# A change to a kernel

A Trainium2 kernel in raw Bass for eight cores. Each change is traced through the code before it is run; then its result is given, and at the end why.

## The inputs

From the reference program:

~~~python
kernel_name = 'mk_hybrid_d1_jaxref_1024_0c121e'
~~~

The reference program's inputs, by name, type and shape, before any split over the cores:

~~~text
L0_attn_a_x: float32 [8, 4096, 1024]
L0_attn_a_Wq: float32 [2048, 1024]
L0_attn_a_Wkv_down: float32 [64, 1024]
L0_attn_a_Wk_up: float32 [2048, 64]
L0_attn_a_Wv_up: float32 [2048, 64]
L0_attn_a_Wo: float32 [1024, 2048]
L0_attn_b_W_A: float32 [1024, 1024]
L0_attn_b_W_B: float32 [1024, 1024]
L0_attn_b_W_C: float32 [1024, 1024]
L0_ffn_signatures_raw: float32 [64, 1024]
L0_ffn_knot_values: float32 [8]
L0_ffn_temperature: float32 [1]
L0_ffn_compress_w1: float32 [1024, 256]
L0_ffn_compress_b1: float32 [256]
L0_ffn_compress_w2: float32 [256, 2]
L0_ffn_compress_b2: float32 [2]
L0_ffn_spline_w1: float32 [64, 2, 16]
L0_ffn_spline_b1: float32 [64, 16]
L0_ffn_spline_w2: float32 [64, 16, 1]
L0_ffn_spline_b2: float32 [64, 1]
L0_ffn_directions: float32 [64, 1024]
L0_ffn_norm_gamma: float32 [1024]
L0_ffn_norm_beta: float32 [1024]
L0_ffn_output_scale: float32 [1]
~~~

## The kernel

This version passes the check below. Parts that the changes do not touch are left out, as marked.

~~~python
import numpy as np
from contextlib import ExitStack
import concourse.bass as bass
import concourse.mybir as mybir
from concourse.bass_utils import run_bass_kernel_spmd
F32 = mybir.dt.float32
BF16 = mybir.dt.bfloat16
AF = mybir.ActivationFunctionType
ALU = mybir.AluOpType
AX = mybir.AxisListType
T = 4096
D = 1024
# ... lines 13 to 26 left out
def build_nc():
    nc = bass.Bass("TRN2", target_bir_lowering=False)
    I = {}
    def inp(name, shape, dt=F32):
        I[name] = nc.dram_tensor(name, shape, dt, kind="ExternalInput").ap()
# ... lines 32 to 44 left out
    xout = nc.dram_tensor("xout", [T, D], F32, kind="ExternalOutput").ap()
    xres = nc.dram_tensor("xres", [T, D], F32, kind="Internal").ap()
# ... lines 47 to 53 left out
    with ExitStack() as stack:
# ... lines 55 to 58 left out
        idn_b = sbt("idn_b", [128, 128], BF16)
# ... lines 60 to 81 left out
        mhalfv = sbt("mhalfv", [128, 2])
# ... lines 83 to 92 left out
        s1A, ssA, m2A, veA, rsA, nbA = [sbt(f"lnA{i}", [128, 2]) for i in range(6)]
        s1B, ssB, m2B, veB, rsB, muB = [sbt(f"lnB{i}", [128, 2]) for i in range(6)]
        s1C, ssC, m2C, veC, rsC, nbC = [sbt(f"lnC{i}", [128, 2]) for i in range(6)]
        cps = sbt("cps", [128, 4])
        cpt = sbt("cpt", [128, 4])
# ... lines 98 to 109 left out
        ohT = sbt("ohT", [64, 256], BF16)
        hm1 = sbt("hm1", [128, 32])
        hm2 = sbt("hm2", [128, 32])
        mgs = sbt("mgs", [128, 4])
        mag = sbt("mag", [128, 2])
        BIG1 = sbt("BIG1", [128, 32768], BF16)
        BIG2 = sbt("BIG2", [128, 32768], BF16)
        WA = sbt("WA", [128, 16384], BF16)
        SCR = sbt("SCR", [128, 6144])
        SCB = sbt("SCB", [128, 8192], BF16)
        psA = pst("psA", [128, 2048])
# ... lines 121 to 123 left out
        S = {n: stack.enter_context(nc.semaphore(n)) for n in SEMS}
# ... lines 125 to 228 left out
        OTp = BIG2[:, 4 * T:8 * T]
# ... lines 230 to 577 left out
        def pe_item(t, x, q):
# ... lines 579 to 607 left out
            else:
# ... lines 609 to 614 left out
                if r < 16:
                    hh, mc = divmod(r, 8)
# ... lines 617 to 721 left out
        def dve_item(v, x):
# ... lines 723 to 726 left out
            elif kind == "s":
# ... lines 728 to 731 left out
                if h:
                    v.wait_ge(S["fb_v"], x + 1)
                    v.scalar_tensor_tensor(JK[jn(a) % 2], VB, 1.0, VB, ALU.mult, ALU.mult,
                                           accum_out=spv[:, w:w + 1]).then_inc(S["sp_j"], 1)
# ... lines 736 to 740 left out
            else:
# ... lines 742 to 744 left out
                if r < 16:
                    hh, mc = divmod(r, 8)
                    dst = lev_out(l)[1][:, mc * 1024 + hh * 512:mc * 1024 + (hh + 1) * 512]
# ... lines 748 to 757 left out
        def dve_spec_dot(v, i, c):
# ... lines 759 to 761 left out
            v.scalar_tensor_tensor(JK[q % 2], WSP[w][:, c * 1024:(c + 1) * 1024], 1.0, VB, ALU.mult, ALU.mult,
                                   accum_out=uf[w][:, c:c + 1]).then_inc(S["sp_j"], 1)
        def dve_spec_u(v, i):
# ... lines 765 to 771 left out
            else:
                v.wait_ge(S[f"sp_u{w}"], NIT - 1)
                ubv = ub[w].rearrange("p (c m) -> p c m", c=8)[:, :, 0]
                v.scalar_tensor_tensor(uf[w][:, 0:8], ubv, 1.0, ubv, ALU.mult, ALU.mult,
                                       accum_out=spv[:, 4 + w:5 + w]).then_inc(S["sp_uu"], 1)
# ... lines 777 to 821 left out
        NG = 16
# ... lines 823 to 828 left out
        scs = SCBf[:, 3592:3736]
# ... lines 830 to 839 left out
        hsb = [WA[:, 11264:13312], WA[:, 13312:15360]]
# ... lines 841 to 845 left out
        R_c = SCR.bitcast(BF16)[:, 0:8192]
# ... lines 847 to 852 stand in the diff
        MI_b = psB_b[:, 0:1024]
# ... lines 854 to 856 left out
        def rs_tile(q, t):
            z = (2 * q + t) % SLOTS
            return SCR[:, z * 1024:(z + 1) * 1024]
# ... lines 860 to 866 left out
        def xnt(q, t):
            o = (2 * q + t) % 4 * 1024
            return XNB[:, o:o + 1024]
        def tr_bank(app, g, t, third):
            return TB[t]
        def sp_tail(y, app):
            src, dst = (I["x"], xres) if app == 0 else (xres, xout)
# ... lines 874 to 881 left out
            def store(g):
                q = app * NG + g
                for t in range(2):
                    y.wait_ge(S["z_v"], 4 * q + 2 * t + 2)
                    y.dma_start(out=dst[g * 256 + t * 128:g * 256 + (t + 1) * 128, :], in_=rs_tile(q, t)
                                ).then_inc(rs_sem(q, t, "st"), 16)
            if app == 0:
                y.wait_ge(S["pw_st"], 80)
                y.wait_ge(S["fb_p"], XU_LAST + 1)
# ... lines 891 to 897 stand in the diff
                if app == 0 and g == 2:
# ... lines 899 to 904 left out
        def pe_scores(t, app, g):
            q = app * NG + g
            if g == 0:
                t.wait_ge(S["cw_ld"], 16)
# ... lines 909 to 914 stand in the diff
                                   sigsT[:, fc * 72:(fc + 1) * 72], start=(fc == 0), stop=(fc == 7))
            ins.then_inc(S["sc_p"], 1)
# ... lines 917 to 924 stand in the diff
                                   xnT[:, fc * 256:(fc + 1) * 256], start=(fc == 0), stop=(fc == 7))
            ins.then_inc(S["cw_p"], 1)
# ... lines 927 to 933 stand in the diff
                                   cw2_b[:, 2 * mc:2 * mc + 2], start=(mc == 0), stop=(mc == 1))
# ... lines 935 to 942 left out
        def pe_spl(t, app, g):
# ... lines 944 to 947 left out
            for a in range(2):
                ins = t.matmul(MI[:, 384 + a * 64:384 + (a + 1) * 64], ohT[0:64, a * 128:(a + 1) * 128], spl_b[0:64, 0:64],
                               start=True, stop=True)
            for a in range(2):
                ins = t.matmul(MI[:, 148 + a:149 + a], ohT[0:64, a * 128:(a + 1) * 128], spl_b[0:64, 64:65],
                               start=True, stop=True)
            ins.then_inc(S["pm_p"], 1)
# ... lines 955 to 971 stand in the diff
                    t.wait_ge(S["t3_a"], 2 * (g - 2) + a + 1)
                elif app == 1 and g == 0:
                    t.wait_ge(S["t3_a"], 2 * NG)
                if q:
                    t.wait_ge(S["tr_a"], 2 * (q - 1) + a + 1)
                for fc in range(8):
                    ins = t.transpose(TB[a][:, fc * 128:(fc + 1) * 128], xnt(q, a)[:, fc * 128:(fc + 1) * 128], idn_b[:])
                ins.then_inc(S["tr_p"], 1)
# ... lines 980 to 988 left out
        SQ_AT = square_places()
        def act_sq(s, kind, q, a, src, acc):
            n = SQ_AT[kind, q, a]
            if n:
                s.wait_ge(S["sq_a"], n)
            s.activation(JKT, src, AF.Square, accum_out=acc[:, a:a + 1]).then_inc(S["sq_a"], 1)
        def act_sq_x2(s, app, g, a):
            q = app * NG + g
            s.wait_ge(S["x2_v"], 2 * q + a + 1)
            act_sq(s, "a", q, a, rs_tile(q, a), ssA)
        def act_sq_y(s, app, g, a):
            q = app * NG + g
            s.wait_ge(S["y_v"], 2 * q + a + 1)
            act_sq(s, "b", q, a, xnt(q, a), ssB)
        def act_sq_x3(s, g, a):
            s.wait_ge(S["z_v"], 4 * g + 2 * a + 2)
            act_sq(s, "c", g, a, rs_tile(g, a), ssC)
        def act_gelu(s, app, g):
            q = app * NG + g
            s.wait_ge(S["cw_p"], q + 1)
            if q:
                s.wait_ge(S["cp_p"], q)
            for mc in range(2):
                s.activation(hge[:, mc * 256:(mc + 1) * 256], CWB[:, mc * 256:(mc + 1) * 256], AF.Gelu,
# ... lines 1013 to 1022 stand in the diff
        def act_tanh_c(s, app, g):
# ... lines 1024 to 1027 left out
            s.activation(cpt[:], cps[:], AF.Tanh).then_inc(S["tc_a"], 1)
        def act_apply_a(s, app, g):
            q = app * NG + g
# ... lines 1031 to 1037 stand in the diff
                             bias=nbA[:, a:a + 1]).then_inc(S["la_a"], 1)
        def act_tr2(s, app, g):
            q = app * NG + g
            if q:
                s.wait_ge(S["sc_p"], q)
                s.wait_ge(S["cw_p"], q)
# ... lines 1044 to 1052 stand in the diff
                g.wait_ge(S["la_a"], 2 * q + a + 1)
                g.dma_start(out=rs_tile(q, a), in_=I["bet"], accum_op=ALU.add).then_inc(rs_sem(q, a, "be"), 16)
        def dve_ln(v, sem, n, s1, ss, m2, ve):
            v.tensor_tensor(m2[:], s1[:], s1[:], ALU.mult).then_inc(S[sem], 1)
            v.wait_ge(S[sem], n + 1)
            v.scalar_tensor_tensor(ve[:], ss[:], float(D), m2[:], ALU.mult, ALU.subtract).then_inc(S[sem], 1)
            v.wait_ge(S[sem], n + 2)
            v.tensor_scalar(ve[:], ve[:], 1.0 / (D * D), 1e-5, ALU.mult, ALU.add).then_inc(S[sem], 1)
        def dve_x2(v, app, g, a):
            q = app * NG + g
            v.wait_ge(rs_sem(q, a, "ld"), rs_cnt(q, a))
            v.wait_ge(S["wo_p"], 2 * q + a + 1)
# ... lines 1065 to 1071 stand in the diff
            v.wait_ge(S["sq_a"], SQ_AT["a", q, 1] + 1)
            v.wait_ge(S["x2_v"], 2 * q + 2)
            if q:
                v.wait_ge(S["la_a"], 2 * q)
            dve_ln(v, "la_v", 4 * q, s1A, ssA, m2A, veA)
        def dve_nba(v, app, g):
# ... lines 1078 to 1089 stand in the diff
            if q:
                v.wait_ge(S["tc_a"], q)
            v.tensor_tensor(cps[:], MI[:, 144:148], cb2_t[:], ALU.add).then_inc(S["cp_v"], 1)
        RT = 20
        def dve_calib(v, n, src, dst):
            rv = S["rt_v"]
            u = pcs.rearrange("p (s j) -> p s j", j=8)
            v.scalar_tensor_tensor(u, src.unsqueeze(2).to_broadcast([128, 16, 8]), 3.5,
                                   cj_t[:].unsqueeze(1).to_broadcast([128, 16, 8]), ALU.mult, ALU.add).then_inc(rv, 1)
            v.wait_ge(rv, n + 1)
            v.tensor_scalar(pcs[:], pcs[:], 0.0, 1.0, ALU.max, ALU.min).then_inc(rv, 1)
            v.wait_ge(rv, n + 2)
            v.tensor_tensor(u, u, dkn[:].unsqueeze(1).to_broadcast([128, 16, 8]), ALU.mult).then_inc(rv, 1)
            v.wait_ge(rv, n + 3)
            v.reduce_sum(dst, u, axis=AX.X).then_inc(rv, 1)
        def dve_first(v, n, src, dst):
            rv = S["rt_v"]
# ... lines 1107 to 1109 left out
            v.wait_ge(rv, n)
            v.reduce_max(mxs[:, 0:2], s3, axis=AX.X).then_inc(rv, 1)
            v.wait_ge(rv, n + 1)
            v.tensor_tensor(e3, s3, mxs[:, 0:2].unsqueeze(2).to_broadcast([128, 2, 8]), ALU.is_ge).then_inc(rv, 1)
# ... lines 1114 to 1116 left out
            v.reduce_max(mxs[:, 2:4], e3, axis=AX.X).then_inc(rv, 1)
            v.wait_ge(rv, n + 4)
            v.tensor_tensor(d3, e3, mxs[:, 2:4].unsqueeze(2).to_broadcast([128, 2, 8]), ALU.is_ge).then_inc(rv, 1)
        def dve_route0(v, app, g):
            q = app * NG + g
            v.wait_ge(S["th_a"], q + 1)
            if q:
                v.wait_ge(S["rt_v"], RT * q)
                v.wait_ge(S["oo_v"], q)
            dve_calib(v, RT * q, tcc[:], gts[:])
        def dve_route1(v, app, g):
            dve_first(v, RT * (app * NG + g) + 4, gts, ohc)
        def dve_route2(v, app, g):
            q = app * NG + g
            rv = S["rt_v"]
            n = RT * q
            th3 = thr.rearrange("p (a s) -> p a s", a=2)
            v.wait_ge(rv, n + 9)
            for a in range(2):
                o4 = ohc[:, a * 8:(a + 1) * 8].unsqueeze(2).to_broadcast([128, 8, 8])
                ins = v.tensor_tensor(prd[:, a * 64:(a + 1) * 64].rearrange("p (c l) -> p c l", c=8),
                                      th3[:, a, :].rearrange("p (c l) -> p c l", c=8), o4, ALU.mult)
            ins.then_inc(rv, 1)
# ... lines 1140 to 1149 stand in the diff
                v.wait_ge(S["oh_p"], q)
            for a in range(2):
                ins = v.tensor_tensor(oh_b[:, a * 64:(a + 1) * 64].rearrange("p (c l) -> p c l", c=8),
                                      ohc[:, a * 8:(a + 1) * 8].unsqueeze(2).to_broadcast([128, 8, 8]),
                                      ohl[:, a * 8:(a + 1) * 8].unsqueeze(1).to_broadcast([128, 8, 8]), ALU.mult)
            ins.then_inc(S["oo_v"], 1)
        def dve_oht(v, app, g):
# ... lines 1157 to 1160 left out
            v.tensor_copy(ohT[0:64, :], MI_b[0:64, 512:768]).then_inc(S["oh_v"], 1)
        def dve_mag(v, app, g):
            q = app * NG + g
# ... lines 1164 to 1186 stand in the diff
            v.tensor_scalar(mag[:], mgs[:, 2:4], oscb[:], None, ALU.mult).then_inc(mv, 1)
        def dve_y(v, app, g, a):
            q = app * NG + g
# ... lines 1190 to 1236 stand in the diff
            o = (mc % 2) * 256
            return t.matmul(SB[mc // 2 % 2][:, o:o + 256], idn_b[:], bblk(i)[:, mc * 256:(mc + 1) * 256],
                            start=True, stop=last)
# ... lines 1240 to 1247 stand in the diff
                t.wait_ge(S["p1_a"], 4 * i + u - 1)
            for m in range(2):
                mc = 2 * u + m
                ins = pe_add_b(t, i, mc, i == 0)
# ... lines 1252 to 1257 left out
        def act_p1(s, i, u):
            dst = H0.rearrange("p (f n) -> p f n", n=257)[:, 2 * u:2 * u + 2, 1:257] if i == NG - 1 else \
                hbuf[i % 2][:, u * 512:(u + 1) * 512].rearrange("p (f n) -> p f n", f=2)
            s.wait_ge(S["p1_p"], 4 * i + u + 1)
            s.activation(dst, SB[u % 2].rearrange("p (f n) -> p f n", f=2), AF.Identity,
                         scale=isig[:, 0:1]).then_inc(S["p1_a"], 1)
        def pe_xb(t, g, u):
            if g == 0 and u == 0:
                t.wait_ge(S["wb_ld"], 16)
                t.wait_ge(S["sg_v"], 4)
            if u == 0:
                t.wait_ge(S["t3_a"], 2 * g + 2)
            if u < 2 and g:
                t.wait_ge(S["p1_a"], 4 * (g - 1) + u + 3)
            if u >= 2:
                t.wait_ge(S["xb_a"], 4 * g + u - 1)
            for m in range(2):
                mc = 2 * u + m
                for kc in range(8):
                    ins = t.matmul(SB[u % 2][:, m * 256:(m + 1) * 256], WBT[:, kc * 1024 + mc * 128:kc * 1024 + (mc + 1) * 128],
# ... lines 1278 to 1283 stand in the diff
                for fc in range(8):
                    ins = t.transpose(TB[a][:, fc * 128:(fc + 1) * 128],
                                      X3N[:, a * 1024 + fc * 128:a * 1024 + (fc + 1) * 128], idn_b[:])
                ins.then_inc(S["t3_p"], 1)
        def ok(g):
            return 0 <= g < NG
        def pe_tail0(t):
            pe_sigma_c(t)
# ... lines 1292 to 1330 stand in the diff
                s.wait_ge(S["t3_p"], 2 * g)
            for a in range(2):
                s.activation(X3N[:, a * 1024:(a + 1) * 1024], rs_tile(g, a), AF.Identity, scale=rsC[:, a:a + 1],
                             bias=nbC[:, a:a + 1]).then_inc(S["lc_a"], 1)
        def act_tr3(s, g):
            if g:
                s.wait_ge(S["xb_p"], 4 * g)
            for a in range(2):
                s.wait_ge(S["t3_p"], 2 * g + a + 1)
                s.copy(f8(xn3T)[:, :, a * 128:(a + 1) * 128], f8(TB[a])).then_inc(S["t3_a"], 1)
        def act_xb(s, g, u):
            if g == 0 and u == 0:
                s.wait_ge(S["isq_v"], 4)
            if g == 12 and u == 0:
                s.wait_ge(S["wo_p"], 2 * 8)
            s.wait_ge(S["xb_p"], 4 * g + u + 1)
            s.activation(bblk(g)[:, u * 512:(u + 1) * 512], SB[u % 2], AF.Identity,
                         scale=sba).then_inc(S["xb_a"], 1)
        def act_tail0(s):
# ... lines 1350 to 1364 stand in the diff
                if ok(k + 1):
                    act_sq_x2(s, 0, k + 1, 0)
# ... lines 1367 to 1394 stand in the diff
            if g:
                v.wait_ge(S["lc_a"], 2 * g)
            dve_ln(v, "lc_v", 4 * g, s1C, ssC, m2C, veC)
        def dve_nbc(v, g):
            v.wait_ge(S["lc_g"], g + 1)
            v.scalar_tensor_tensor(nbC[:], s1C[:], -1.0 / D, rsC[:], ALU.mult, ALU.mult).then_inc(S["lc_v"], 1)
        def dve_tail0(v):
# ... lines 1402 to 1404 left out
            for k in range(-1, NG + 2):
# ... lines 1406 to 1416 stand in the diff
                if ok(k + 1):
# ... lines 1418 to 1442 stand in the diff
        def pool_tail0(g):
            g.wait_ge(S["at_pv"], NST * NKT)
            g.dma_start(out=cw1_b, in_=I["cw1"]).then_inc(S["cw_ld"], 16)
            g.dma_start(out=f8(ATr), in_=dram8(I["waT"])).then_inc(S["ar_ld"], 16)
# ... lines 1447 to 1456 stand in the diff
        Hv = [H0.rearrange("p (f n) -> p f n", n=257), H1.rearrange("p (f n) -> p f n", n=257)]
        KSW = [R_a, R_b, R_c, R_a]
        def pool_chunk(g):
# ... lines 1460 to 1467 left out
            g.wait_ge(S["z_v"], 4 * NG)
# ... lines 1469 to 1477 stand in the diff
                d = 1 << s
                ps = psA if s % 2 == 0 else psB
                t.wait_ge(S[f"ks_ld{s}"], 16)
                if s == 0:
                    t.wait_ge(S["p1_a"], 4 * NG)
                    t.wait_ge(S["y_v"], 2 * NG)
                    t.wait_ge(S["tr_a"], 2 * NG)
# ... lines 1485 to 1511 stand in the diff
                ps = psA if s % 2 == 0 else psB
                p8 = ps.rearrange("p (f n) -> p f n", f=8)
                src, dst = Hv[s % 2], Hv[(s + 1) % 2]
                if s:
                    v.wait_ge(S["ks_v"], 5 * s)
                else:
                    v.wait_ge(S["p1_a"], 4 * NG)
# ... lines 1519 to 1538 stand in the diff
            if u >= 2:
                t.wait_ge(S["st_a"], 4 * i + u - 1)
            for m in range(2):
                mc = 2 * u + m
                pe_add_b(t, i, mc, False)
                for kc in range(8):
                    rhs = Hv[0][:, kc, 0:256] if i == 0 else hsb[(i - 1) % 2][:, kc * 256:(kc + 1) * 256]
                    ins = t.matmul(SB[u % 2][:, m * 256:(m + 1) * 256], ATr[:, kc * 1024 + mc * 128:kc * 1024 + (mc + 1) * 128],
                                   rhs, start=False, stop=(kc == 7))
            ins.then_inc(S["st_p"], 1)
        def act_step(s, i, u):
            s.wait_ge(S["st_p"], 4 * i + u + 1)
            if u == 0 and i >= 2:
                s.wait_ge(S["wo_p"], 2 * (NG + i - 2) + 2)
            s.activation(hsb[i % 2][:, u * 512:(u + 1) * 512], SB[u % 2], AF.Identity,
                         scale=isig[:, 0:1]).then_inc(S["st_a"], 1)
        def pe_ys(t, g, a):
            q = NG + g
            if a == 0:
# ... lines 1558 to 1654 stand in the diff
                    dve_mag(v, 1, k)
                    dve_y(v, 1, k, 0)
                    dve_y(v, 1, k, 1)
# ... lines 1658 to 1666 stand in the diff
        def _(t):
# ... lines 1668 to 1755 left out
~~~

## The check

Each version is built for the chip and then run in the instruction-level simulator with its race detector on. The run must end, and the outputs must be finite and agree with the reference within bounds. A version can fail by a data race, a semaphore race, a deadlock, NaN or inf, wrong values, a read of memory that it has not written, or a refusal by the build. The simulator fills memory that was never written with NaN and refuses most reads of bytes that still belong to an earlier tile. The race detector takes semaphore waits and drains, with what follows from them, as order. Queue order serves between TensorE's matmuls and transposes, except in the row-tile case below; on another engine it does not order a compute instruction's write after an earlier compute instruction's read, whatever the distance. It also counts as data races, when nothing orders them, two engines on one PSUM bank and 32-partition quadrant, reads included; two matmuls from different row tiles of one tiling mode into one bank and quadrant; and two Pool instructions in which different Q7 cores both read or both write the same 16 partitions, the cores being counted from each operand's start partition. A wait on an engine's compute instruction covers its earlier compute instructions. Most reads of SBUF or PSUM bytes last written under another tensor's name are refused, padding included.

## Change 1, to the kernel above

~~~diff
--- before.py
+++ after.py
@@ -847,6 +847,8 @@
         R_d = WA[:, 0:8192]
         CT = R_b
         Y = psA[:, 0:1024]
+        Y2 = psA[:, 1024:2048]
+        YT = [Y, Y2]
         TB = [psA_b[:, 2048:3072], psB_b[:, 1024:2048]]
         CWB = psA[:, 1536:2048]
         MI = psB[:, 0:512]
@@ -891,7 +893,7 @@
                 y.dma_start(out=gam_t, in_=I["gam"]).then_inc(S["gb_ld"], 16)
             else:
                 y.wait_ge(S["lc_a"], 2 * NG)
-                y.wait_ge(S["ks_p"], 3)
+                y.wait_ge(S["ks_p"], 12)
                 for z in range(SLOTS):
                     y.wait_ge(S[f"rs_st{z}"], 16 * len(range(z, 2 * NG, SLOTS)))
             for g in range(3):
@@ -909,6 +911,7 @@
             t.wait_ge(S["tr_a"], 2 * q + 2)
             if q:
                 t.wait_ge(S["m_v"], 8 * q)
+                t.wait_ge(S["th_a"], q)
             for a in range(2):
                 for fc in range(8):
                     ins = t.matmul(MI[:, a * 72:(a + 1) * 72], xnT[:, fc * 256 + a * 128:fc * 256 + (a + 1) * 128],
@@ -917,8 +920,10 @@
         def pe_cw(t, app, g):
             q = app * NG + g
             t.wait_ge(S["tr_a"], 2 * q + 2)
-            if q:
-                t.wait_ge(S["ge_a"], 2 * q)
+            if g + 1 < NG:
+                t.wait_ge(S["x2_v"], 2 * q + 4)
+            else:
+                t.wait_ge(S["y_v"], 2 * q)
             for mc in range(2):
                 for fc in range(8):
                     ins = t.matmul(CWB[:, mc * 256:(mc + 1) * 256], cw1_b[:, fc * 256 + mc * 128:fc * 256 + (mc + 1) * 128],
@@ -927,7 +932,7 @@
         def pe_comp(t, app, g):
             q = app * NG + g
             t.wait_ge(S["ge_a"], 2 * q + 2)
-            t.wait_ge(S["sc_v"], q + 1)
+            t.wait_ge(S["th_a"], q + 1)
             for a in range(2):
                 for mc in range(2):
                     ins = t.matmul(MI[:, 144 + 2 * a:146 + 2 * a], hge[:, mc * 256 + a * 128:mc * 256 + (a + 1) * 128],
@@ -955,17 +960,23 @@
         def pe_dirs(t, app, g, a):
             q = app * NG + g
             if a:
-                t.wait_ge(S["y_v"], 2 * q + 1)
+                t.wait_ge(S["ge_a"], 2 * q + 2)
+                if g + 1 < NG:
+                    t.wait_ge(S["tr_a"], 2 * q + 3)
+                else:
+                    t.wait_ge(S["t3_a"], 2 * (NG - 1))
             elif g + 1 < NG:
-                t.wait_ge(S["x2_v"], 2 * q + 4)
+                t.wait_ge(S["x2_v"], 2 * q + 3)
             else:
                 t.wait_ge(S["y_v"], 2 * q)
             for n in range(2):
-                ins = t.matmul(Y[:, n * 512:(n + 1) * 512], ohT[0:64, a * 128:(a + 1) * 128],
+                ins = t.matmul(YT[a][:, n * 512:(n + 1) * 512], ohT[0:64, a * 128:(a + 1) * 128],
                                dirs_b[:, n * 512:(n + 1) * 512], start=True, stop=True)
             ins.then_inc(S["di_p"], 1)
         def pe_tr2(t, app, g):
             q = app * NG + g
+            if g >= 2:
+                t.wait_ge(S["y_v"], 2 * (q - 2) + 2)
             for a in range(2):
                 t.wait_ge(S["la_a"], 2 * q + a + 1)
                 if app == 0 and g >= 2:
@@ -1013,10 +1024,10 @@
                              bias=cb1_c[:, mc:mc + 1]).then_inc(S["ge_a"], 1)
         def act_tanh_s(s, app, g):
             q = app * NG + g
-            s.wait_ge(S["sc_v"], q + 1)
+            s.wait_ge(S["sc_p"], q + 1)
             if q:
                 s.wait_ge(S["rt_v"], RT * q)
-            sc3 = scs.rearrange("p (a s) -> p a s", a=2)
+            sc3 = MI[:, 0:144].rearrange("p (a s) -> p a s", a=2)
             s.activation(tcc.rearrange("p (a l) -> p a l", a=2), sc3[:, :, 64:72], AF.Tanh, scale=thsc[:])
             s.activation(thr.rearrange("p (a s) -> p a s", a=2), sc3[:, :, 0:64], AF.Tanh,
                          scale=thsc[:]).then_inc(S["th_a"], 1)
@@ -1031,7 +1042,7 @@
             s.wait_ge(S["la_v"], 4 * q + 4)
             for a in range(2):
                 if app == 1 and g == 0:
-                    s.wait_ge(S["sq_p"], NSEQ)
+                    s.wait_ge(S["sq_p"], 2 * NSEQ)
                 if 2 * q + a >= 4:
                     s.wait_ge(S["z_v"], 4 * (q - 2) + 2 * a + 1)
                 s.activation(xnt(q, a), rs_tile(q, a), AF.Identity, scale=rsA[:, a:a + 1],
@@ -1044,9 +1055,9 @@
             for a in range(2):
                 s.wait_ge(S["tr_p"], 2 * q + a + 1)
                 s.copy(f8(xnT)[:, :, a * 128:(a + 1) * 128], f8(TB[a])).then_inc(S["tr_a"], 1)
-        def pool_pow(g, sem_in, n, dst, src, sem_out):
+        def pool_rstd(g, sem_in, n, dst, src, w, sem_out):
             g.wait_ge(S[sem_in], n)
-            g.tensor_tensor(dst[:], src[:], mhalfv[:, 0:2], ALU.pow).then_inc(S[sem_out], 1)
+            g.tensor_tensor(dst, src, mhalfv[:, 0:w], ALU.pow).then_inc(S[sem_out], 1)
         def pool_beta(g, app, gg):
             q = app * NG + gg
             for a in range(2):
@@ -1065,7 +1076,7 @@
             if q and a == 0:
                 v.wait_ge(S["la_v"], 4 * q)
             scale = 1.0 if app == 0 else isig[:, 2:3]
-            v.scalar_tensor_tensor(rs_tile(q, a), Y, scale, rs_tile(q, a), ALU.mult, ALU.add,
+            v.scalar_tensor_tensor(rs_tile(q, a), YT[a], scale, rs_tile(q, a), ALU.mult, ALU.add,
                                    accum_out=s1A[:, a:a + 1]).then_inc(S["x2_v"], 1)
         def dve_lna(v, app, g):
             q = app * NG + g
@@ -1078,12 +1089,6 @@
             q = app * NG + g
             v.wait_ge(S["la_g"], q + 1)
             v.scalar_tensor_tensor(nbA[:], s1A[:], -1.0 / D, rsA[:], ALU.mult, ALU.mult).then_inc(S["la_v"], 1)
-        def dve_sc(v, app, g):
-            q = app * NG + g
-            v.wait_ge(S["sc_p"], q + 1)
-            if q:
-                v.wait_ge(S["th_a"], q)
-            v.tensor_copy(scs, MI[:, 0:144]).then_inc(S["sc_v"], 1)
         def dve_cp(v, app, g):
             q = app * NG + g
             v.wait_ge(S["cp_p"], q + 1)
@@ -1140,10 +1145,14 @@
             v.wait_ge(rv, n + 10)
             v.reduce_sum(tcl.rearrange("p (a l) -> p a l", a=2),
                          prd.rearrange("p (a c l) -> p a l c", a=2, c=8), axis=AX.X).then_inc(rv, 1)
-            v.wait_ge(rv, n + 11)
+        def dve_route3(v, app, g):
+            n = RT * (app * NG + g)
+            v.wait_ge(S["rt_v"], n + 11)
             dve_calib(v, n + 11, tcl[:], gts[:])
+        def dve_route4(v, app, g):
+            n = RT * (app * NG + g)
             dve_first(v, n + 15, gts, ohl)
-            v.wait_ge(rv, n + 20)
+            v.wait_ge(S["rt_v"], n + 20)
         def dve_onehot(v, app, g):
             q = app * NG + g
             if q:
@@ -1164,23 +1173,24 @@
             mv = S["m_v"]
             n = 8 * q
             pr = MI[:, 384:512].rearrange("p (a s) -> p a s", a=2)
-            c3 = cpt.rearrange("p (a i) -> p a i", a=2)
-            h1 = hm1.rearrange("p (a s) -> p a s", a=2)
-            h2 = hm2.rearrange("p (a s) -> p a s", a=2)
             v.wait_ge(S["pm_p"], q + 1)
             v.wait_ge(S["tc_a"], q + 1)
             if q:
                 v.wait_ge(S["y_v"], 2 * q)
+            h1 = hm1.rearrange("p (a s) -> p a s", a=2)
+            h2 = hm2.rearrange("p (a s) -> p a s", a=2)
+            c3 = cpt.rearrange("p (a i) -> p a i", a=2)
             v.tensor_tensor(h1, pr[:, :, 0:16], c3[:, :, 0:1].to_broadcast([128, 2, 16]), ALU.mult).then_inc(mv, 1)
-            v.tensor_tensor(h2, pr[:, :, 16:32], c3[:, :, 1:2].to_broadcast([128, 2, 16]), ALU.mult).then_inc(mv, 1)
-            v.wait_ge(mv, n + 2)
-            v.tensor_tensor(hm1[:], hm1[:], hm2[:], ALU.add).then_inc(mv, 1)
+            v.wait_ge(mv, n + 1)
+            for a in range(2):
+                v.scalar_tensor_tensor(h2[:, a, :], pr[:, a, 16:32], cpt[:, 2 * a + 1:2 * a + 2], h1[:, a, :],
+                                       ALU.mult, ALU.add).then_inc(mv, 1)
             v.wait_ge(mv, n + 3)
-            v.tensor_tensor(h1, h1, pr[:, :, 32:48], ALU.add).then_inc(mv, 1)
+            v.tensor_tensor(h1, h2, pr[:, :, 32:48], ALU.add).then_inc(mv, 1)
             v.wait_ge(mv, n + 4)
-            v.scalar_tensor_tensor(h2, h1, 0.0, pr[:, :, 48:64], ALU.max, ALU.mult).then_inc(mv, 1)
-            v.wait_ge(mv, n + 5)
-            v.reduce_sum(mgs[:, 0:2], h2, axis=AX.X).then_inc(mv, 1)
+            for a in range(2):
+                v.scalar_tensor_tensor(h2[:, a, :], h1[:, a, :], 0.0, pr[:, a, 48:64],
+                                       ALU.max, ALU.mult, accum_out=mgs[:, a:a + 1]).then_inc(mv, 1)
             v.wait_ge(mv, n + 6)
             v.tensor_tensor(mgs[:, 2:4], mgs[:, 0:2], MI[:, 148:150], ALU.add).then_inc(mv, 1)
             v.wait_ge(mv, n + 7)
@@ -1190,47 +1200,51 @@
             if a == 0:
                 v.wait_ge(S["m_v"], 8 * (q + 1))
                 if q:
-                    v.wait_ge(S["lb_v"], 4 * q)
+                    v.wait_ge(S["lb_v"], 8 * q)
             v.wait_ge(S["di_p"], 2 * q + a + 1)
             v.wait_ge(S["tr_p"], 2 * q + a + 1)
-            v.scalar_tensor_tensor(xnt(q, a), Y, mag[:, a:a + 1], xnt(q, a), ALU.mult, ALU.add,
+            v.scalar_tensor_tensor(xnt(q, a), YT[a], mag[:, a:a + 1], xnt(q, a), ALU.mult, ALU.add,
                                    accum_out=s1B[:, a:a + 1]).then_inc(S["y_v"], 1)
-        def dve_lnb(v, app, g):
-            q = app * NG + g
-            v.wait_ge(S["sq_a"], SQ_AT["b", q, 1] + 1)
-            v.wait_ge(S["y_v"], 2 * q + 2)
+        def dve_lnb(v, app, g, a):
+            q = app * NG + g
+            n = 8 * q + 4 * a
+            bv = S["lb_v"]
+            s1, ss, m2, ve, mu = (x[:, a:a + 1] for x in (s1B, ssB, m2B, veB, muB))
+            v.wait_ge(S["sq_a"], SQ_AT["b", q, a] + 1)
+            v.wait_ge(S["y_v"], 2 * q + a + 1)
             if q:
-                v.wait_ge(S["z_v"], 4 * q)
-            dve_ln(v, "lb_v", 4 * q, s1B, ssB, m2B, veB)
-            v.tensor_scalar(muB[:], s1B[:], 1.0 / D, None, ALU.mult).then_inc(S["lb_v"], 1)
+                v.wait_ge(S["z_v"], 4 * q - 2 + 2 * a)
+            v.tensor_tensor(m2, s1, s1, ALU.mult).then_inc(bv, 1)
+            v.tensor_scalar(mu, s1, 1.0 / D, None, ALU.mult).then_inc(bv, 1)
+            v.wait_ge(bv, n + 1)
+            v.scalar_tensor_tensor(ve, ss, float(D), m2, ALU.mult, ALU.subtract).then_inc(bv, 1)
+            v.wait_ge(bv, n + 3)
+            v.tensor_scalar(ve, ve, 1.0 / (D * D), 1e-5, ALU.mult, ALU.add).then_inc(bv, 1)
         def dve_z0(v, app, g, a):
             q = app * NG + g
-            if a == 0:
-                v.wait_ge(S["lb_v"], 4 * q + 4)
-                if app == 0 and g:
-                    v.wait_ge(S["lc_v"], 4 * g)
+            v.wait_ge(S["lb_v"], 8 * q + 4 * a + 2)
+            if a == 0 and app == 0 and g:
+                v.wait_ge(S["lc_v"], 4 * g)
             v.wait_ge(S["z_v"], 4 * q + 2 * a)
             v.scalar_tensor_tensor(tz, xnt(q, a), muB[:, a:a + 1], gam_t, ALU.subtract, ALU.mult).then_inc(S["z_v"], 1)
         def dve_z1(v, app, g, a):
             q = app * NG + g
             v.wait_ge(S["z_v"], 4 * q + 2 * a + 1)
-            v.wait_ge(S["lb_g"], q + 1)
+            v.wait_ge(S["lb_g"], 2 * q + a + 1)
             v.wait_ge(rs_sem(q, a, "be"), rs_cnt(q, a))
             v.scalar_tensor_tensor(rs_tile(q, a), tz, rsB[:, a:a + 1], rs_tile(q, a), ALU.mult, ALU.add,
                                    accum_out=s1C[:, a:a + 1]).then_inc(S["z_v"], 1)
         def pe_wo(t, g, a):
             if g % 2 == 0 and a == 0:
                 t.wait_ge(S["at_ov"], NOV * (2 * g + 4))
-            if a:
-                t.wait_ge(S["x2_v"], 2 * g + 1)
-            elif g >= 2:
-                t.wait_ge(S["y_v"], 2 * (g - 2) + 2)
+            if g >= 2:
+                t.wait_ge(S["y_v"], 2 * (g - 2) + 1 + a)
             elif g == 1:
-                t.wait_ge(S["x2_v"], 2)
+                t.wait_ge(S["x2_v"], 1 + a)
             for hp in range(4):
                 o = (g // 2 * 4 + hp) * 512 + (g % 2) * 256 + a * 128
                 for n in range(2):
-                    ins = t.matmul(Y[:, n * 512:(n + 1) * 512], OTp[:, o:o + 128],
+                    ins = t.matmul(YT[a][:, n * 512:(n + 1) * 512], OTp[:, o:o + 128],
                                    WVO[:, hp * 1024 + n * 512:hp * 1024 + (n + 1) * 512], start=(hp == 0), stop=(hp == 3))
             ins.then_inc(S["wo_p"], 1)
         def pe_add_b(t, i, mc, last):
@@ -1240,8 +1254,9 @@
         def pe_p1(t, i, u):
             if i == 1 and u == 0:
                 t.wait_ge(S["ar_ld"], 16)
+            if u < 2:
+                t.wait_ge(S["xb_a"], 4 * i + 3 + u)
             if u == 0:
-                t.wait_ge(S["xb_a"], 4 * (i + 1))
                 if i:
                     t.wait_ge(S["p1_a"], 4 * i)
             if u >= 2:
@@ -1278,6 +1293,8 @@
                                    xn3T[:, kc * 256:(kc + 1) * 256], start=(kc == 0), stop=(kc == 7))
             ins.then_inc(S["xb_p"], 1)
         def pe_tr3(t, g):
+            t.wait_ge(S["x2_v"], 2 * min(g + 2, NG - 1) + 2)
+            t.wait_ge(S["y_v"], 2 * g + 2)
             for a in range(2):
                 t.wait_ge(S["lc_a"], 2 * g + a + 1)
                 t.wait_ge(S["tr_a"], 2 * min(g + 1, NG - 1) + a + 1)
@@ -1292,39 +1309,36 @@
             for k in range(-1, NG + 2):
                 if ok(k):
                     pe_scores(t, 0, k)
-                if ok(k + 1):
-                    pe_wo(t, k + 1, 0)
                 if ok(k - 2):
                     pe_p1(t, k - 2, 0)
                     pe_p1(t, k - 2, 1)
+                if ok(k + 1):
+                    pe_wo(t, k + 1, 0)
+                    pe_wo(t, k + 1, 1)
+                if ok(k - 2):
                     pe_p1(t, k - 2, 2)
+                    pe_p1(t, k - 2, 3)
+                if ok(k - 1):
+                    pe_tr3(t, k - 1)
                 if ok(k):
                     pe_cw(t, 0, k)
-                if ok(k + 1):
-                    pe_wo(t, k + 1, 1)
-                if ok(k - 1):
-                    pe_tr3(t, k - 1)
-                if ok(k - 2):
-                    pe_p1(t, k - 2, 3)
                 if ok(k - 1):
                     pe_xb(t, k - 1, 0)
+                    pe_xb(t, k - 1, 1)
                 if ok(k):
                     pe_comp(t, 0, k)
+                if ok(k - 1):
+                    pe_xb(t, k - 1, 2)
+                if ok(k):
                     pe_oht(t, 0, k)
-                if ok(k - 1):
-                    pe_xb(t, k - 1, 1)
+                if ok(k + 1):
+                    pe_tr2(t, 0, k + 1)
                 if ok(k):
                     pe_spl(t, 0, k)
-                if ok(k - 1):
-                    pe_xb(t, k - 1, 2)
-                if ok(k + 1):
-                    pe_tr2(t, 0, k + 1)
-                if ok(k):
                     pe_dirs(t, 0, k, 0)
+                    pe_dirs(t, 0, k, 1)
                 if ok(k - 1):
                     pe_xb(t, k - 1, 3)
-                if ok(k):
-                    pe_dirs(t, 0, k, 1)
         def act_apply_c(s, g):
             s.wait_ge(S["lc_v"], 4 * g + 4)
             if g:
@@ -1350,15 +1364,17 @@
             s.wait_ge(S["fb_p"], XU_LAST + 1)
             s.wait_ge(S["pw_st"], 80)
             for k in range(-1, NG + 2):
+                if ok(k - 1):
+                    act_sq_y(s, 0, k - 1, 0)
                 if ok(k):
                     act_tanh_s(s, 0, k)
+                if ok(k - 1):
+                    act_sq_y(s, 0, k - 1, 1)
                 if ok(k - 2):
                     act_p1(s, k - 2, 0)
+                    act_p1(s, k - 2, 1)
                 if ok(k - 1):
                     act_sq_x3(s, k - 1, 0)
-                if ok(k - 2):
-                    act_p1(s, k - 2, 1)
-                if ok(k - 1):
                     act_sq_x3(s, k - 1, 1)
                 if ok(k - 2):
                     act_p1(s, k - 2, 2)
@@ -1367,28 +1383,25 @@
                 if ok(k - 1):
                     act_apply_c(s, k - 1)
                     act_tr3(s, k - 1)
-                if ok(k):
-                    act_gelu(s, 0, k)
-                if ok(k + 1):
-                    act_sq_x2(s, 0, k + 1, 1)
                 if ok(k - 2):
                     act_p1(s, k - 2, 3)
+                if ok(k + 1):
+                    act_sq_x2(s, 0, k + 1, 1)
+                if ok(k):
+                    act_gelu(s, 0, k)
                 if ok(k - 1):
                     act_xb(s, k - 1, 0)
+                    act_xb(s, k - 1, 1)
+                if ok(k + 1):
+                    act_apply_a(s, 0, k + 1)
+                if ok(k - 1):
+                    act_xb(s, k - 1, 2)
                 if ok(k):
                     act_tanh_c(s, 0, k)
                 if ok(k + 1):
-                    act_apply_a(s, 0, k + 1)
-                if ok(k - 1):
-                    act_xb(s, k - 1, 1)
-                    act_xb(s, k - 1, 2)
-                if ok(k + 1):
                     act_tr2(s, 0, k + 1)
                 if ok(k - 1):
                     act_xb(s, k - 1, 3)
-                if ok(k):
-                    act_sq_y(s, 0, k, 0)
-                    act_sq_y(s, 0, k, 1)
         def dve_lnc(v, g):
             v.wait_ge(S["sq_a"], SQ_AT["c", g, 1] + 1)
             v.wait_ge(S["z_v"], 4 * g + 4)
@@ -1406,11 +1419,10 @@
                 if k == 0:
                     for j in range(10):
                         dve_norm(v, NST - 1, j)
-                if ok(k):
-                    dve_sc(v, 0, k)
-                if ok(k - 1):
-                    dve_lnb(v, 0, k - 1)
+                if ok(k - 1):
+                    dve_lnb(v, 0, k - 1, 0)
                     dve_z0(v, 0, k - 1, 0)
+                    dve_lnb(v, 0, k - 1, 1)
                     dve_z1(v, 0, k - 1, 0)
                     dve_z0(v, 0, k - 1, 1)
                     dve_z1(v, 0, k - 1, 1)
@@ -1418,25 +1430,22 @@
                     dve_x2(v, 0, k + 1, 0)
                 if ok(k - 1):
                     dve_lnc(v, k - 1)
+                    dve_nbc(v, k - 1)
+                if ok(k + 1):
+                    dve_x2(v, 0, k + 1, 1)
                 if ok(k):
                     dve_route0(v, 0, k)
-                if ok(k - 1):
-                    dve_nbc(v, k - 1)
-                if ok(k):
                     dve_route1(v, 0, k)
-                if ok(k + 1):
-                    dve_x2(v, 0, k + 1, 1)
-                if ok(k):
                     dve_route2(v, 0, k)
+                if ok(k + 1):
+                    dve_lna(v, 0, k + 1)
+                    dve_nba(v, 0, k + 1)
+                if ok(k):
+                    dve_route3(v, 0, k)
+                    dve_route4(v, 0, k)
+                    dve_cp(v, 0, k)
                     dve_onehot(v, 0, k)
-                if ok(k + 1):
-                    dve_lna(v, 0, k + 1)
-                if ok(k):
-                    dve_cp(v, 0, k)
                     dve_oht(v, 0, k)
-                if ok(k + 1):
-                    dve_nba(v, 0, k + 1)
-                if ok(k):
                     dve_mag(v, 0, k)
                     dve_y(v, 0, k, 0)
                     dve_y(v, 0, k, 1)
@@ -1447,10 +1456,11 @@
             pool_sigma_c(g)
             for k in range(-1, NG + 2):
                 if ok(k - 1):
-                    pool_pow(g, "lb_v", 4 * (k - 1) + 3, rsB, veB, "lb_g")
-                    pool_pow(g, "lc_v", 4 * (k - 1) + 3, rsC, veC, "lc_g")
-                if ok(k + 1):
-                    pool_pow(g, "la_v", 4 * (k + 1) + 3, rsA, veA, "la_g")
+                    pool_rstd(g, "lb_v", 8 * (k - 1) + 4, rsB[:, 0:1], veB[:, 0:1], 1, "lb_g")
+                    pool_rstd(g, "lb_v", 8 * (k - 1) + 8, rsB[:, 1:2], veB[:, 1:2], 1, "lb_g")
+                    pool_rstd(g, "lc_v", 4 * (k - 1) + 3, rsC[:], veC[:], 2, "lc_g")
+                if ok(k + 1):
+                    pool_rstd(g, "la_v", 4 * (k + 1) + 3, rsA[:], veA[:], 2, "la_g")
                     pool_beta(g, 0, k + 1)
         KSP = 4
         NSEQ = 15
@@ -1469,9 +1479,9 @@
             g.wait_ge(S["t3_p"], 2 * NG)
             g.dma_start(out=f8(R_d), in_=dram8(m256_d)).then_inc(S["ks_ld4"], 16)
             g.memset(Hv[0][:, :, 0:1], 0.0).then_inc(S["h0_g"], 1)
-            g.wait_ge(S["ks_p"], 1)
+            g.wait_ge(S["ks_p"], 4)
             g.dma_start(out=f8(R_a), in_=dram8(m128_d)).then_inc(S["ks_ld3"], 16)
-            g.wait_ge(S["ks_p"], 2)
+            g.wait_ge(S["ks_p"], 8)
             g.dma_start(out=f8(CT), in_=dram8(I["wcT"])).then_inc(S["ct_ld"], 16)
         def pe_chunk(t):
             for s in range(KSP):
@@ -1485,27 +1495,35 @@
                     t.wait_ge(S["t3_a"], 2 * NG)
                     t.wait_ge(S["ge_a"], 2 * NG)
                     t.wait_ge(S["xb_a"], 4 * NG)
-                else:
-                    t.wait_ge(S["ks_v"], 5 * s)
                 if s == 1:
                     t.wait_ge(S["m_v"], 8 * NG)
                 for mc in range(8):
                     for kc in range(8):
+                        if s and mc == 0 and kc % 2 == 0:
+                            t.wait_ge(S["ks_v"], 5 * s - 3 + kc // 2)
                         ins = t.matmul(ps[:, mc * 256:mc * 256 + 256 - d], KSW[s][:, kc * 1024 + mc * 128:kc * 1024 + (mc + 1) * 128],
                                        Hv[s % 2][:, kc, 1:257 - d], start=(kc == 0), stop=(kc == 7))
-                ins.then_inc(S["ks_p"], 1)
+                    if mc % 2:
+                        ins.then_inc(S["ks_p"], 1)
             t.wait_ge(S["ks_ld4"], 16)
             for j in range(1, NSEQ + 1):
-                if j == 1:
-                    t.wait_ge(S["ks_v"], 5 * KSP)
-                else:
-                    t.wait_ge(S["sq_v"], j - 1)
-                for mc in range(8):
-                    for kc in range(8):
-                        ins = t.matmul(psA[:, (j % 2) * 512 + mc * 16:(j % 2) * 512 + (mc + 1) * 16],
-                                       R_d[:, kc * 1024 + mc * 128:kc * 1024 + (mc + 1) * 128],
-                                       Hv[0][:, kc, 1 + 16 * (j - 1):1 + 16 * j], start=(kc == 0), stop=(kc == 7))
-                ins.then_inc(S["sq_p"], 1)
+                for mh, kh in ((0, 0), (1, 0), (0, 1), (1, 1)):
+                    if mh == 0:
+                        if j == 1:
+                            t.wait_ge(S["ks_v"], 5 * KSP - 2 + 2 * kh)
+                        else:
+                            t.wait_ge(S["sq_v"], 2 * (j - 1) - 1 + kh)
+                    o = (j % 2) * 1024 + mh * 512
+                    if kh == 0:
+                        t.matmul(psA[:, o:o + 64], idn_b[:], Hv[0][:, 4 * mh:4 * mh + 4, 1 + 16 * j:1 + 16 * (j + 1)],
+                                 start=True, stop=False)
+                    for mc in range(4):
+                        for kc in range(4 * kh, 4 * kh + 4):
+                            ins = t.matmul(psA[:, o + mc * 16:o + (mc + 1) * 16],
+                                           R_d[:, kc * 1024 + (4 * mh + mc) * 128:kc * 1024 + (4 * mh + mc + 1) * 128],
+                                           Hv[0][:, kc, 1 + 16 * (j - 1):1 + 16 * j], start=False, stop=(mc == 3 and kc == 7))
+                    if kh:
+                        ins.then_inc(S["sq_p"], 1)
         def dve_chunk(v):
             for s in range(KSP):
                 d = 1 << s
@@ -1519,20 +1537,21 @@
                     v.wait_ge(S["xb_p"], 4 * NG)
                     v.wait_ge(S["z_v"], 4 * NG)
                 v.tensor_copy(dst[:, :, 1:1 + d], src[:, :, 1:1 + d]).then_inc(S["ks_v"], 1)
-                v.wait_ge(S["ks_p"], s + 1)
                 for c in range(4):
+                    v.wait_ge(S["ks_p"], 4 * s + c + 1)
                     v.tensor_tensor(dst[:, 2 * c:2 * c + 2, 1 + d:257], p8[:, 2 * c:2 * c + 2, 0:256 - d],
                                     src[:, 2 * c:2 * c + 2, 1 + d:257], ALU.add).then_inc(S["ks_v"], 1)
             for j in range(1, NSEQ + 1):
-                v.wait_ge(S["sq_p"], j)
                 if j == 1:
                     v.wait_ge(S["ks_v"], 5 * KSP)
-                hv = Hv[0][:, :, 1 + 16 * j:1 + 16 * (j + 1)]
-                v.tensor_tensor(hv, psA[:, (j % 2) * 512:(j % 2) * 512 + 128].rearrange("p (f n) -> p f n", f=8), hv,
-                                ALU.add).then_inc(S["sq_v"], 1)
+                for mh in range(2):
+                    o = (j % 2) * 1024 + mh * 512
+                    hv = Hv[0][:, 4 * mh:4 * mh + 4, 1 + 16 * j:1 + 16 * (j + 1)]
+                    v.wait_ge(S["sq_p"], 2 * j - 1 + mh)
+                    v.tensor_copy(hv, psA[:, o:o + 64].rearrange("p (f n) -> p f n", f=4)).then_inc(S["sq_v"], 1)
         def pe_step(t, i, u):
             if i == 0 and u == 0:
-                t.wait_ge(S["sq_v"], NSEQ)
+                t.wait_ge(S["sq_v"], 2 * NSEQ)
                 t.wait_ge(S["h0_g"], 1)
             if u == 0 and i:
                 t.wait_ge(S["st_a"], 4 * i)
@@ -1558,97 +1577,95 @@
                 t.wait_ge(S["st_a"], 4 * g + 4)
                 if g == 0:
                     t.wait_ge(S["ct_ld"], 16)
-            if a:
-                t.wait_ge(S["x2_v"], 2 * q + 1)
-            elif g >= 2:
-                t.wait_ge(S["y_v"], 2 * (q - 2) + 2)
+            if g >= 2:
+                t.wait_ge(S["y_v"], 2 * (q - 2) + 1 + a)
             elif g == 1:
-                t.wait_ge(S["x2_v"], 2 * q)
+                t.wait_ge(S["x2_v"], 2 * q - 1 + a)
             for n in range(2):
                 for kc in range(8):
-                    ins = t.matmul(Y[:, n * 512:(n + 1) * 512], hsb[g % 2][:, kc * 256 + a * 128:kc * 256 + (a + 1) * 128],
+                    ins = t.matmul(YT[a][:, n * 512:(n + 1) * 512], hsb[g % 2][:, kc * 256 + a * 128:kc * 256 + (a + 1) * 128],
                                    CT[:, kc * 1024 + n * 512:kc * 1024 + (n + 1) * 512], start=(kc == 0), stop=(kc == 7))
             ins.then_inc(S["wo_p"], 1)
         def pe_tail1(t):
             for k in range(-2, NG + 1):
                 if ok(k):
                     pe_scores(t, 1, k)
-                if ok(k + 1):
-                    pe_ys(t, k + 1, 0)
                 if ok(k + 2):
                     pe_step(t, k + 2, 0)
-                if ok(k + 1):
+                    pe_step(t, k + 2, 1)
+                if ok(k + 1):
+                    pe_ys(t, k + 1, 0)
                     pe_ys(t, k + 1, 1)
+                if ok(k + 2):
+                    pe_step(t, k + 2, 2)
                 if ok(k):
                     pe_cw(t, 1, k)
                 if ok(k + 2):
-                    pe_step(t, k + 2, 1)
-                    pe_step(t, k + 2, 2)
+                    pe_step(t, k + 2, 3)
                 if ok(k):
                     pe_comp(t, 1, k)
                     pe_oht(t, 1, k)
-                if ok(k + 2):
-                    pe_step(t, k + 2, 3)
+                if ok(k + 1):
+                    pe_tr2(t, 1, k + 1)
                 if ok(k):
                     pe_spl(t, 1, k)
-                if ok(k + 1):
-                    pe_tr2(t, 1, k + 1)
-                if ok(k):
                     pe_dirs(t, 1, k, 0)
                     pe_dirs(t, 1, k, 1)
         def act_tail1(s):
             for k in range(-2, NG + 1):
                 if ok(k):
                     act_tanh_s(s, 1, k)
+                if ok(k - 1):
+                    act_sq_y(s, 1, k - 1, 0)
+                    act_sq_y(s, 1, k - 1, 1)
                 if ok(k + 2):
                     act_step(s, k + 2, 0)
+                    act_step(s, k + 2, 1)
                 if ok(k + 1):
                     act_sq_x2(s, 1, k + 1, 0)
+                if ok(k + 2):
+                    act_step(s, k + 2, 2)
+                if ok(k + 1):
                     act_sq_x2(s, 1, k + 1, 1)
                 if ok(k):
                     act_gelu(s, 1, k)
                 if ok(k + 2):
-                    act_step(s, k + 2, 1)
-                    act_step(s, k + 2, 2)
+                    act_step(s, k + 2, 3)
+                if ok(k + 1):
+                    act_apply_a(s, 1, k + 1)
                 if ok(k):
                     act_tanh_c(s, 1, k)
                 if ok(k + 1):
-                    act_apply_a(s, 1, k + 1)
-                if ok(k + 2):
-                    act_step(s, k + 2, 3)
-                if ok(k + 1):
                     act_tr2(s, 1, k + 1)
-                if ok(k):
-                    act_sq_y(s, 1, k, 0)
-                    act_sq_y(s, 1, k, 1)
         def dve_tail1(v):
             for k in range(-2, NG + 1):
                 if ok(k):
-                    dve_sc(v, 1, k)
-                if ok(k - 1):
-                    dve_lnb(v, 1, k - 1)
+                    dve_route0(v, 1, k)
+                if ok(k - 1):
+                    dve_lnb(v, 1, k - 1, 0)
                     dve_z0(v, 1, k - 1, 0)
+                if ok(k):
+                    dve_route1(v, 1, k)
+                if ok(k + 1):
+                    dve_x2(v, 1, k + 1, 0)
+                if ok(k - 1):
                     dve_z1(v, 1, k - 1, 0)
-                if ok(k + 1):
-                    dve_x2(v, 1, k + 1, 0)
-                if ok(k):
-                    dve_route0(v, 1, k)
-                    dve_route1(v, 1, k)
+                    dve_lnb(v, 1, k - 1, 1)
                 if ok(k + 1):
                     dve_x2(v, 1, k + 1, 1)
+                if ok(k - 1):
+                    dve_z0(v, 1, k - 1, 1)
                 if ok(k):
                     dve_route2(v, 1, k)
+                if ok(k + 1):
+                    dve_lna(v, 1, k + 1)
+                    dve_nba(v, 1, k + 1)
+                if ok(k):
+                    dve_route3(v, 1, k)
+                    dve_route4(v, 1, k)
+                    dve_cp(v, 1, k)
                     dve_onehot(v, 1, k)
-                if ok(k + 1):
-                    dve_lna(v, 1, k + 1)
-                if ok(k):
-                    dve_cp(v, 1, k)
-                if ok(k - 1):
-                    dve_z0(v, 1, k - 1, 1)
-                if ok(k):
                     dve_oht(v, 1, k)
-                if ok(k + 1):
-                    dve_nba(v, 1, k + 1)
                 if ok(k - 1):
                     dve_z1(v, 1, k - 1, 1)
                 if ok(k):
@@ -1658,9 +1675,10 @@
         def pool_tail1(g):
             for k in range(-2, NG + 1):
                 if ok(k - 1):
-                    pool_pow(g, "lb_v", 4 * (NG + k - 1) + 3, rsB, veB, "lb_g")
-                if ok(k + 1):
-                    pool_pow(g, "la_v", 4 * (NG + k + 1) + 3, rsA, veA, "la_g")
+                    pool_rstd(g, "lb_v", 8 * (NG + k - 1) + 4, rsB[:, 0:1], veB[:, 0:1], 1, "lb_g")
+                    pool_rstd(g, "lb_v", 8 * (NG + k - 1) + 8, rsB[:, 1:2], veB[:, 1:2], 1, "lb_g")
+                if ok(k + 1):
+                    pool_rstd(g, "la_v", 4 * (NG + k + 1) + 3, rsA[:], veA[:], 2, "la_g")
                     pool_beta(g, 1, k + 1)
         block = stack.enter_context(nc.Block())
         @block.tensor
~~~

### Trace

1. The diff, hunk by hunk.
 - `Y2 = psA[:, 1024:2048]` and `YT`: PSUM banks 2 and 3, which hold `TB[0]` (bank 2) and `CWB` (bank 3).
 - Sync wait on `ks_p` goes from 3 to 12.
 - `pe_scores`, `pe_cw`, `pe_comp`, `pe_dirs`, `pe_tr2`, `pe_tr3`, `pe_wo`, `pe_ys`: new waits (`th_a`, `x2_v`, `y_v`, `ge_a`, `tr_a`, `t3_a`) and `YT[a]`.
 - `act_tanh_s` reads `MI` (bank 4) directly; `dve_sc` is gone.
 - `act_apply_a`: `sq_p` becomes 2*NSEQ.
 - `pool_rstd` replaces `pool_pow`; `lb_v` counts 8 and `lb_g` 2 per group.
 - `dve_route2` is split; `dve_mag` is rewritten with 8 `m_v` increments.
 - `dve_lnb`, `dve_z0`, `dve_z1` work per half; `pe_p1` waits per `u`.
 - Loop orders change in tail0 and tail1 on PE, ACT and DVE.
 - `pe_chunk`/`dve_chunk`: `ks_p` counts 4 per step, with waits per `kc` pair; the sequential part uses an identity matmul, two halves `mh`, and `sq_p`/`sq_v` two per `j`.

2. Does `Y2` collide with `TB[0]` or `CWB` in tail0? PE order at k is `wo(k+1,1)`, `tr3(k-1)`, `cw(k)`, `tr2(k+1)`, `dirs(k,1)`. At k=5, `wo(6,1)` waits `y_v` >= 2*4+2 = 10, the read of `dirs(4,1)`. `tr3(4)` waits `x2_v` >= 14, the read of `wo(6,1)`; `cw(5)` waits `x2_v` 14 as well. `tr2(6)` waits `la_a`, which follows x2(6), and `t3_a` for tr3(4). `dirs(5,1)` waits `ge_a` 12 and `tr_a` 13, the reads of banks 3 and 2. At k=0, `wo(1,1)` follows `scores(0)`, which waits `tr_a` 2. At k=15, `cw` waits `y_v` 30, and `dirs(15,1)` waits `t3_a` 30. Each handoff is ordered. For `wo(0,1)` the earlier attention users of banks 2 and 3 are in left-out lines.

3. Does the ACT read of `MI` race in bank 4? `act_tanh_s` waits `sc_p` q+1; `pe_comp` waits `th_a` q+1, and the next `pe_scores` waits `th_a` q and `m_v` 8q. On DVE, `dve_cp` now precedes `dve_onehot`, so a wait on `oo_v` covers it. Closed on the printed lines.

4. `dve_mag` counts: 1 for h1, 2 for the two h2 products (3), the add (4), two accumulating products (6), sum (7), scale (8). The waits are n+1, n+3, n+4, n+6, n+7. Each instruction has at most one PSUM tensor input, as the Trainium skill's PSUM page demands of VectorE.

5. `lb_v`: m2 (1), mu (2), ve (3), ve (4) per half, with waits n+1 and n+3. Pool waits 8q+4 and 8q+8. `dve_z0` needs +2, which covers mu. Reuse: half 0 waits `z_v` 4q-2, half 1 waits 4q. `s1B` is rewritten only after `lb_v` 8q. The counts agree.

6. `rt_v`: 4, 9, 10, 11, 15, 20, so RT=20 still holds across route0 to route4.

7. Does moving `act_sq_y` break `SQ_AT`, whose table is left out and unchanged? Before, ACT ran y(k) at the end of iteration k, then x3(k) at the start of k+1. Now y(k) starts iteration k+1, then x3(k), then x2(k+2). The sequence of squares is identical; in tail1 it is x2(k+1), y(k), x2(k+2) both ways, with y(15) at k=16.

8. Deadlock in tail0 at a middle k? DVE `z1(k-1,0)` needs `lb_g`, which Pool gives after `lnb`. `x2(k+1,1)` follows `nbc`, and PE `tr3` waits for it after p1 u=3, which needs only `p1_a` 4i+2. ACT then does tr3, p1 u=3, x2 square 1, gelu, xb 0. `comp` then feeds `dve_cp`, `onehot`, `oht`, `spl`, `mag`. In tail1 `apply_a(k+1)` needs z0(k-1,1), which DVE issues before `lna`. No cycle is found.

9. Chunk steps, s=0..3. `ks_v` counts within step s-1: 5s-4 after the copy, 5s-3 after c=0, up to 5s after c=3. PE waits `5 * s - 3 + kc // 2` at kc=0,2,4,6, so kc pair c is read after chunk c. DVE chunk c reads one bank after `ks_p` 4s+c+1, while PE has gone on to the next bank. Pool's 4 and 8 and Sync's 12 mark whole steps 0, 1 and 2. This closes.

10. Sequential part, j=1. Step s=3 writes `Hv[(3+1)%2]` = `Hv[0]`. DVE increments `ks_v`: 16 after the copy of columns 1:9, then c=0 → 17 (f 0,1), c=1 → 18 (f 2,3), c=2 → 19 (f 4,5), c=3 → 20 (f 6,7), each writing columns 9:257. PE's loop is `for mh, kh in ((0, 0), (1, 0), (0, 1), (1, 1))`.
 - (0,0): mh == 0, so `t.wait_ge(S["ks_v"], 5 * KSP - 2 + 2 * kh)` is a wait for 18. The identity matmul reads f 0..3, columns 17:33, and the weights part reads kc 0..3, columns 1:17. Both are covered.
 - (1,0): mh is 1, so no wait. `kh == 0`, so the identity matmul reads `Hv[0][:, 4 * mh:4 * mh + 4, 1 + 16 * j:...]` = f 4..7, columns 17:33.
 - (0,1): the wait for 20 comes only now.

11. Does another wait order f 4..7 before that read? PE's only other `ks_v` waits so far are in step 3 and end at 5*3-3+3 = 15. `ks_ld4` is a Pool DMA of `R_d`, started before step 0's end, and says nothing of DVE's chunks 2 and 3. `ks_p` is incremented by PE itself. So the DVE writes counted 19 and 20 cover f 4..7, columns 9:257, which include 17:33, and nothing orders them with the PE read at (1,0). The two engines' queues are independent, so the identity matmul can also pick up step 2's old values.

12. Later trips: j=2 waits `sq_v` 1 for kh=0 and 2 for kh=1. Columns 33:49 were last written by step 3, and PE met `ks_v` 20 at j=1. j=15 reads up to column 257, within range. The banks alternate: j odd uses 2 and 3, j even 0 and 1, and DVE's copy of j-1 is on the other pair. `sq_p` rises by two per j, so DVE's `2 * j - 1 + mh` fits, as do both 2*NSEQ waits. Only j=1 is exposed.

13. Weighing: the bank sharing in the tails, the semaphore counts and the engine orders hold on the printed lines. The one fault is at j=1, half mh=1, where the identity matmul reads `Hv[0]` f 4..7 under a wait for `ks_v` 18 while DVE's writes 19 and 20 are unordered with it. The semaphore order lacks this edge on every schedule. The forecast is a data race between DVE's `tensor_tensor` and TensorE's matmul; wrong values could follow from it but come second.

Verdict before the run: it fails with a data race (chance of passing: 4 in 100).

### Result

The version failed with a data race.

~~~text
RaceCondition: Single-core race (core 0)
READ(SCB) without proper synchronization with prior op WRITE(SCB) which is DVE instruction #2023, but this READ is only synchronized with DVE instructions through #2022.
Prior Instruction I-27574 : DVE TensorTensor out=[dt.bfloat16@SCB_set+5133:[[8192, 128], [257, 2], [1, 248]]] in=[dt.float32@psB_set+1024:[[2048, 128], [256, 2], [1, 248]], dt.bfloat16@BIG1_set+29709:[[32768, 128], [257, 2], [1, 248]]] op=AluOpType.add  update:S[ks_v]++1
Current Instruction I-14189 :  PE Matmult out=[dt.float32@psA_set+1536:[[2048, 128], [1, 64]]] in=[dt.bfloat16@SCB_set+5141:[[8192, 128], [257, 4], [1, 16]], dt.bfloat16@idn_b_set:[[128, 128], [1, 128]]] start_tensor_calc=True stop_tensor_calc=False tile_size=(128, 128) tile_position=(0, 0) 
~~~

## Trying a fix

Steps 10 and 11 found it: DVE #2023, the add into `SCB_set+5133`, is chunk c=2 (`ks_v` 19), while PE's matmul reads `SCB_set+5141` after `ks_v` 18. The (1,0) half at `j == 1` needs `ks_v` 20 first. Later `j` inherit it.

~~~diff
--- before.py
+++ after.py
@@ -1514,4 +1514,6 @@
                         else:
                             t.wait_ge(S["sq_v"], 2 * (j - 1) - 1 + kh)
+                    elif j == 1 and kh == 0:
+                        t.wait_ge(S["ks_v"], 5 * KSP)
                     o = (j % 2) * 1024 + mh * 512
                     if kh == 0:
~~~

The wait for `ks_v` 20 now stands before the identity matmul over f 4..7, so both late DVE chunks are ordered before it. DVE reaches 20 using only `ks_p` 16, which PE gave before the sequential part, so no cycle arises. No count or accumulation flag changes. What remains is a fault hidden behind this one, in the tail 1 order or in bank sharing that rests on unprinted lines; a pass is the likelier result. Chance of passing: 85 in 100.

The patched version passed the check.

The run confirms that count 20 before (1,0) orders the identity matmul; the patched version was not run on a chip. The patch cures the fault with the exact count that f 4..7 need. It gives up the overlap of mh=1's kc 0..3 products with c=2 and c=3. The forecast's "using only `ks_p` 16" is false: `dve_chunk` also waits for `p1_a`, `xb_p`, `z_v` and its own `ks_v`. No hunk was tested alone.

## Why change 1 failed

TensorE and VectorE run independent streams, as the Trainium skill's architecture page states, so a PE read of DVE's output needs a semaphore wait that covers that write. Before the change, PE waited for `5 * KSP` at j=1 and DVE itself added the state, so no matmul read f 4..7 early. On a chip the matmul can read old columns, and DVE's `tensor_copy` then puts the stale sum into `Hv[0]`; not run.

The trace in hindsight. The forecast was right, and steps 10 and 11 decided it. Step 11 is false in "can also pick up step 2's old values": s=2 writes `Hv[(2+1)%2]`, which is `Hv[1]`; the old contents of `Hv[0]` come from s=1. Its claim that PE's only other `ks_v` waits so far are in step 3 is also false: `if s and mc == 0 and kc % 2 == 0` makes them in steps 1 and 2 too, but those are lower and 15 stays the highest. Recounted and sound are 18 and 20 in step 10, 15 in step 11 and the `sq_v` waits 1 and 2 in step 12. The end of step 2 and step 3's `oo_v` cover rest on left-out lines. The patched version, with its one added wait, passes, which settles in the simulator the doubts of steps 2, 3 and 8 about bank handoffs and deadlock.

To carry over. When a loop is split into halves with one wait per half and an operand from an accumulate moves into a matmul, list every region each matmul reads, the added identity matmul included, and check that a wait before it in issue order covers that region's last write.
